# Two-stage masked cross-attention with output projection and layer normalisation

A Trainium2 kernel in raw Bass, and a series of changes to it. Each change is traced through the code, then its result is given.

The kernel runs eight chunks of 512 query rows through a single-head attention, a 16-head attention over 154 context keys, an output projection and a layer normalisation. Every engine walks the same periods of 16 steps, and `step_jobs` lists the numbered PE jobs of each step in three places. Jobs rotate through three PSUM banks: the PE raises `filled`, ACT raises `act_part` and the DVE raises `emptied`, and the waits on them are computed from the job number. Large operands are split into a high and a low part and multiplied as three products, while Pool scales the softmax rows and applies gamma and beta. SP issues the loads and stores, and semaphore counts alone order the engines.

## The inputs

The reference program's inputs, by name, type and shape:

~~~text
x: float32 [4, 1024, 256]
ctx_1024: float32 [4, 154, 256]
L0_xattn_Wq: float32 [256, 256]
L0_xattn_Wk: float32 [256, 256]
L0_xattn_Wv: float32 [256, 256]
L1_xattn_W_Q: float32 [256, 1024]
L1_xattn_W_K: float32 [256, 1024]
L1_xattn_W_V: float32 [256, 1024]
L1_xattn_W_O: float32 [1024, 256]
L1_xattn_ln_gamma: float32 [256]
L1_xattn_ln_beta: float32 [256]
~~~

## The kernel

This version passes the check below. Parts that the changes do not touch are left out, as marked.

~~~python
import concourse.bass as bass
from concourse import mybir
from contextlib import ExitStack
F32 = mybir.dt.float32
F32R = mybir.dt.float32r
ALU = mybir.AluOpType
ACT = mybir.ActivationFunctionType
AX = mybir.AxisListType
P = 128
B, S, J, D = 4, 1024, 154, 256
H, DK = 16, 64
KD = D // P
JT = J - P
TR = 32
JP = P + TR
JW = 192
CH = 512
NT = CH // P
NC = B * S // CH
G = 4
HG = H // G
NS = G * NT
PAIR = 2 * DK
EPS = 1e-5
MASKED = -1.0e9
ZEROED, BLANKED = 6, 5
BANKS = 3
PLACES = ("first", "mid", "last")
KV_STEPS = ((2, 5, 9, 13), (2, 6, 10, 14))
CTX_STEP, X_STEP = 0, 0
PROJECT_STEPS = (7, 8)
NORM_STEPS = (4, 6)
def step_jobs(c, s):
    own, prev, nxt = 0 <= c < NC, 1 <= c <= NC, -1 <= c < NC - 1
    second = c % 2 == 1
    b = c // 2
    at = {place: [] for place in PLACES}
    if nxt and second and s == 0:
        at["last"].append(("mix0", b + 1))
    if nxt and second and s == 1:
        at["last"].append(("values0", b + 1))
    if nxt:
        for kind, start in (("turn_y", 4), ("attend0", 3), ("turn_p0", 2), ("scores0", 1)):
            t, between = divmod(s - start, 2)
            if 0 <= t < NT and not between:
                at["mid"].append((kind, c + 1, t))
    if s % 2 == 0:
        g, pair = divmod(s // 2 - 2, 2)
        if g >= 0 and own:
            at["mid"].append(("attend", c, g, pair))
        if g < 0 and prev:
            at["mid"].append(("attend", c - 1, G + g, pair))
    else:
        g, pair = divmod((s + 5) // 2, 2)
        if g < G and own:
            at["first"].append(("queries", c, g, pair))
        if g >= G and nxt:
            at["first"].append(("queries", c + 1, g - G, pair))
    for half in range(2):
        g, r = divmod(s - PROJECT_STEPS[half], NT)
        if r == 0 and g >= 0 and own:
            at["last"].append(("project", c, g, half))
        if r == 0 and g < 0 and prev:
            at["last"].append(("project", c - 1, g + G, half))
    if s in KV_STEPS[second]:
        g = KV_STEPS[second].index(s)
        if second and nxt:
            at["last"].append(("keys", b + 1, g))
        if not second and own:
            at["last"].append(("values", b, g))
    return at
SETUP_JOBS = [("fold0",)]
BY_DVE_ALONE = ("attend0", "project")
def number_jobs():
    order = list(SETUP_JOBS)
    for c in range(-1, NC + 1):
        for s in range(NS):
            at = step_jobs(c, s)
            order += [job for place in PLACES for job in at[place]]
    return ({job: k for k, job in enumerate(order)},
            {job: k for k, job in enumerate(j for j in order if j[0] not in BY_DVE_ALONE)})
JOB, ACT_JOB = number_jobs()
def bank_of(job):
    return JOB[job] % BANKS
class Period:
    def __init__(self, c0, i=None):
        self.c, self.i = c0, i
    def at(self, count):
        base = count(self.c)
        if self.i is None:
            return base
        rise = count(self.c + 2) - base
        assert count(self.c + 4) == base + 2 * rise
        return base + self.i * rise if rise else base
    def moved(self, job, c):
        by = c - self.c
        if not by:
            return job
        if job[0] in ("keys", "values", "values0", "mix0"):
            by //= 2
        return (job[0], job[1] + by) + job[2:]
    def done(self, job):
        return self.at(lambda c: JOB[self.moved(job, c)] + 1)
    def done_act(self, job):
        return self.at(lambda c: ACT_JOB[self.moved(job, c)] + 1)
    @property
    def own(self):
        return 0 <= self.c < NC
    @property
    def next(self):
        return -1 <= self.c < NC - 1
    def scored(self, s):
        if s + 2 < NS:
            return (self.c, s + 2) if self.own else None
        return (self.c + 1, s + 2 - NS) if self.next else None
    def summed(self, s):
        if s + 1 < NS:
            return (self.c, s + 1) if self.own else None
        return (self.c + 1, s + 1 - NS) if self.next else None
    def splits_weights(self, s):
        second = self.c % 2 == 1
        if s + 1 in KV_STEPS[second] and (self.next if second else self.own):
            return KV_STEPS[second].index(s + 1)
        return None
    def splits_ctx(self, s):
        return s == CTX_STEP and self.c % 2 == 1 and self.next
    def splits_x(self, s):
        return s == X_STEP and self.next
def kv_job_before(c, w):
    b = c // 2
    if c % 2 == 1:
        return ("keys", b + 1, w - 1) if w else ("values", b, G - 1)
    return ("values", b, w - 1) if w else ("keys", b, G - 1)
def run_periods(engine, period):
    period(Period(-1))
    period(Period(0))
    with engine.Fori(0, (NC - 2) // 2) as i:
        period(Period(1, i))
        period(Period(2, i))
    period(Period(NC - 1))
    period(Period(NC))
def cross_attention(nc, xT, x, ctxT, wq0T, wk0T, wv0, wq, wk, wv, wo, gamma, beta, out):
    es = ExitStack()
    with es:
        def sb(name, shape, dt=F32):
            return es.enter_context(nc.sbuf_tensor(name, shape, dt))
        def sem(name):
            return es.enter_context(nc.semaphore(name))
        def split(name, shape):
            return sb(name + "_hi", shape, F32R), sb(name + "_lo", shape, F32R)
# ... lines 151 to 203 left out
        def raw_tail(k):
            return ctx_raw[:, k, P:JP].unsqueeze(1).broadcast_to([P, HG, TR])
        score_bank = [es.enter_context(nc.psum_tensor(f"scores{n}", [P, 512], F32)) for n in range(BANKS)]
        job_bank = [es.enter_context(nc.psum_tensor(f"job{n}", [P, 512], F32)) for n in range(BANKS)]
        turned_main = es.enter_context(nc.psum_tensor("turned_main", [P, 512], F32))
        turned_tail = es.enter_context(nc.psum_tensor("turned_tail", [P, 512], F32))
# ... lines 210 to 260 left out
        def _(sp):
            def ahead(value):
                return value if isinstance(value, int) else sp.snap(value)
            def period(per):
                c, second = per.c, per.c % 2 == 1
                w = wk_v if second else wv_v
                loads_kv = per.next if second else per.own
                place = {}
                if per.next:
                    place["x"] = ahead(per.at(lambda c: c + 2) % NC)
                if second and per.next:
                    place["ctx"] = ahead(per.at(lambda c: (c + 1) // 2 + 1) % B)
                if c >= 1:
                    place["out"] = [ahead(per.at(lambda c: 2 * (c - 1) + half)) for half in range(2)]
                for s in range(NS):
                    if s == 0 and loads_kv:
                        for g in range(2):
                            if c >= 0:
                                sp.wait_ge(wkv_lo, per.at(lambda c: G * (c + 1) - 2 + g + 1))
                            sp.dma_start(wkv_raw[:, g, :, :], w[g]).then_inc(wkv_in[g], 16)
                    if s == CTX_STEP + 1 and second and per.next:
                        sp.wait_ge(ctx_lo, per.at(lambda c: (c + 1) // 2 + 1))
                        sp.dma_start(ctx_raw[:, :, 0:J], ctx_v[place["ctx"]]).then_inc(ctx_in, 16)
                    if s == X_STEP + 1 and per.next:
                        sp.wait_ge(x_lo, per.at(lambda c: c + 2))
                        sp.dma_start(xT_raw[:, :, :], xT_v[place["x"]]).then_inc(xT_in, 16)
                    if s == 11 and per.next:
                        sp.wait_ge(emptied, per.done(("attend0", c + 1, NT - 1)))
                        sp.dma_start(x_rows[:, :, :], x_v[place["x"]]).then_inc(x_rows_in, 16)
                    g = per.splits_weights(s)
                    if g is not None and g < 2:
                        sp.wait_ge(wkv_lo, per.at(lambda c: G * (c + 1) + g + 1))
                        sp.dma_start(wkv_raw[:, g, :, :], w[g + 2]).then_inc(wkv_in[g], 16)
                    for half in range(2):
                        if c >= 1 and s == NORM_STEPS[half] + 2:
                            sp.wait_ge(shifted, per.at(lambda c: 2 * (c - 1) + half + 1))
                            sp.dma_start(out_v[place["out"][half]],
                                         normed[:, half, :, :]).then_inc(normed_free[half], 16)
                    if c == -1 and s == 1:
                        sp.dma_start(wq_raw, wq.rearrange("(k p) n -> p k n", p=P)).then_inc(wq_in, 16)
                        sp.dma_start(wo_raw, wo.rearrange("(k p) n -> p k n", p=P)).then_inc(wo_in, 16)
                if c == -1:
                    sp.dma_start(gamma_b[:, :], gamma.partition_broadcast(P)).then_inc(affine_in, 16)
                    sp.dma_start(beta_b[:, :], beta.partition_broadcast(P)).then_inc(affine_in, 16)
            for dst, src in ((wk0_raw, wk0T), (wq0_raw, wq0T), (wv0_raw, wv0)):
                sp.dma_start(dst, src.rearrange("(k p) n -> p k n", p=P)).then_inc(small_in, 16)
            sp.wait_ge(zeroed, 1)
            sp.dma_start(ctx_raw[:, :, 0:J], ctx_v[0]).then_inc(ctx_in, 16)
            sp.dma_start(xT_raw[:, :, :], xT_v[0]).then_inc(xT_in, 16)
            sp.dma_start(x_rows[:, :, :], x_v[0]).then_inc(x_rows_in, 16)
            run_periods(sp, period)
            for half in range(2):
                sp.wait_ge(normed_free[half], 16 * NC + 1)
            sp.wait_ge(xT_in, 16 * (NC + 1))
            sp.wait_ge(x_rows_in, 16 * (NC + 1))
            sp.wait_ge(ctx_in, 16 * (B + 1))
        @block.gpsimd
        def _(pool):
            for half in range(2):
                pool.memset(normed[:, half, :, :], 0.0).then_inc(normed_free[half], 1)
            pool.memset(probs[:, :, :], 0.0).then_inc(blanked, 1)
            for blank in (*v_tail, *keys):
                pool.memset(blank[:, :, :].bitcast(F32), 0.0).then_inc(blanked, 1)
            pool.wait_ge(zeroed, 3)
            pool.affine_select(out=ident[:, :], in_=ident[:, :], compare_op=ALU.not_equal, fill=1.0,
                               base=0, pattern=[[-1, P]], channel_multiplier=1).then_inc(shaped, 1)
            for t in range(2):
                pool.affine_select(out=mask[:, t, :], in_=mask[:, t, :], compare_op=ALU.is_ge,
                                   fill=MASKED, base=t * P, pattern=[[-1, J]],
                                   channel_multiplier=1).then_inc(shaped, 1)
            def affine(per, half):
                k = per.at(lambda c: 2 * (c - 1) + half + 1)
                pool.wait_ge(centred, k)
                pool.tensor_tensor(normed[:, half, :, :], normed[:, half, :, :],
                                   gamma_b[:, :].unsqueeze(1).broadcast_to([P, 2, D]), ALU.mult)\
                    .then_inc(scaled, 1)
                pool.wait_ge(scaled, k)
                pool.tensor_tensor(normed[:, half, :, :], normed[:, half, :, :],
                                   beta_b[:, :].unsqueeze(1).broadcast_to([P, 2, D]), ALU.add)\
                    .then_inc(shifted, 1)
            def period(per):
                for s in range(NS):
                    at = per.summed(s)
                    if at:
                        c1, s1 = at
                        by = c1 - per.c
                        t = s1 % NT
                        pool.wait_ge(inv_ready, per.at(lambda c: NS * (c + by) + s1 + 1))
                        if c1 > 0 or s1 >= 2:
                            pool.wait_ge(turned, per.at(lambda c: NS * (c + by) + s1 - 1))
                        o = HG * P
                        for dst, first, keys_in in ((probs[:, s1 % 2, 0:o], 0, P), (probs[:, s1 % 2, o:], P, JT)):
                            dst = dst.rearrange("p (h j) -> p h j", h=HG)[:, :, 0:keys_in]
                            last = pool.tensor_tensor(
                                dst, exps[:, s1 % 2, :, first:first + keys_in],
                                inv_sums[:, t, :].unsqueeze(2).broadcast_to([P, HG, keys_in]), ALU.mult)
                        last.then_inc(probs_ready, 1)
                    for half in range(2):
                        if per.c >= 1 and s == NORM_STEPS[half]:
                            pool.wait_ge(var_ready, per.at(lambda c: 2 * (c - 1) + half + 1))
                            pool.tensor_tensor(rstd[:, half, :], var_eps[:, half, :], minus_half[:, :],
                                               ALU.pow).then_inc(rstd_ready, 1)
                        if per.c >= 1 and s == NORM_STEPS[half] + 1:
                            if per.c == 1 and half == 0:
                                pool.wait_ge(affine_in, 32)
                            affine(per, half)
            run_periods(pool, period)
        @block.scalar
        def _(act):
            def copy(dst, src, scale=1.0):
                return act.activation(dst, src, ACT.Copy, scale=scale)
            def job(per, job, bank):
                kind = job[0]
                if kind in BY_DVE_ALONE:
                    return
                if kind != "scores0":
                    act.wait_ge(filled, per.done(job))
                if kind == "fold0":
                    last = copy(fold[0][:, :, :], bank[:, :].rearrange("p (k n) -> p k n", k=KD), 1.0 / 16)
# ... lines 380 to 384 left out
                elif kind == "scores0":
                    t = job[2]
                    act.wait_ge(max0_ready, per.at(lambda c: NT * (c + 1) + t + 1))
                    last = act.activation(exps0[:, t % 2, :], bank[:, 0:J], ACT.Exp,
                                          bias=neg_max0[:, t % 2:t % 2 + 1],
# ... lines 390 to 407 left out
                elif kind == "keys":
                    g = job[2]
                    src = bank[:, 0:2 * JW].rearrange("p (k n) -> p k n", k=2)
                    for a in range(2):
                        r = slice(a * DK, (a + 1) * DK)
                        last = copy(keys[0][r, 2 * g:2 * g + 2, a * J:(a + 1) * J], src[r, :, 0:J], 1.0 / 8)
                last.then_inc(act_part, 1)
            def jobs(per, s, place):
                for j in step_jobs(per.c, s)[place]:
                    job(per, j, job_bank[bank_of(j)])
            def period(per):
                for s in range(NS):
                    c, g, t = per.c, s // NT, s % NT
                    if c == -1 and s == 2:
                        act.wait_ge(blanked, BLANKED)
                    if c == -1 and s in (4, 12):
                        w, raw = (wq_s, wq_raw) if s == 4 else (wo_s, wo_raw)
                        act.wait_ge(wq_in if s == 4 else wo_in, 16)
                        copy(w[0][:, :, :].rearrange("p k n -> p (k n)"), raw).then_inc(setup_hi, 1)
                    if per.splits_ctx(s):
                        act.wait_ge(ctx_in, per.at(lambda c: 16 * ((c + 1) // 2 + 1)))
                        copy(ctx[0][:, :, :], ctx_raw[:, :, :])
                        for k in range(KD):
                            last = copy(ctx_tail[0][:, k, :, :], raw_tail(k))
                        last.then_inc(ctx_hi, 1)
                    if per.splits_x(s):
                        act.wait_ge(xT_in, per.at(lambda c: 16 * (c + 2)))
                        copy(xs[0][:, :, :], xT_raw[:, :, :]).then_inc(x_hi, 1)
                    w = per.splits_weights(s)
                    if w is not None:
                        if kv_job_before(c, w) in JOB:
                            act.wait_ge(filled, per.done(kv_job_before(c, w)))
                        act.wait_ge(wkv_in[w % 2], per.at(lambda c: 16 * (2 * (c + 1) + w // 2 + 1)))
                        copy(wkv[0][:, :, :], wkv_raw[:, w % 2, :, :]).then_inc(wkv_hi, 1)
                    jobs(per, s, "first")
                    if per.own:
                        act.wait_ge(turned, per.at(lambda c: NS * c + s + 1))
                        if c == 0 and s == 0:
                            act.wait_ge(setup_lo, 5)
                        if t == 0:
                            over = ("attend", c, g - 2, 1) if g >= 2 else ("attend", c - 1, g + 2, 1)
                            if over in JOB:
                                act.wait_ge(filled, per.done(over))
                        copy(pt_main[:, g % 2, :, t * P:(t + 1) * P],
                             turned_main[:, :].rearrange("p (h n) -> p h n", h=HG)).then_inc(main_out, 1)
                        if t == NT - 1:
                            over = ("attend", c, g - 1, 1) if g >= 1 else ("attend", c - 1, G - 1, 1)
                            if over in JOB:
                                act.wait_ge(filled, per.done(over))
                            copy(pt_tail[0][:, :], turned_tail[:, :]).then_inc(tail_hi, 1)
                    jobs(per, s, "mid")
                    if per.scored(s):
                        c1, s1 = per.scored(s)
                        by = c1 - c
                        t1 = s1 % NT
                        for pair in range(2):
                            u = 2 * s1 + pair
                            if pair == 0 and (c1 > 0 or s1 >= 2):
                                act.wait_ge(probs_ready, per.at(lambda c: NS * (c + by) + s1 - 1))
                            act.wait_ge(max_ready, per.at(lambda c: 2 * NS * (c + by) + u + 1))
                            for a in range(2):
                                h = 2 * pair + a
                                last = act.activation(
                                    exps[:, s1 % 2, h, :], score_bank[u % BANKS][:, a * J:(a + 1) * J],
                                    ACT.Exp, bias=neg_max[:, t1, h:h + 1], accum_out=sums[:, t1, h:h + 1])
                            last.then_inc(exp_ready, 1)
                    jobs(per, s, "last")
            act.wait_ge(small_in, 48)
            for dst, src in ((wk0_s[0], wk0_raw), (wq0_s[0], wq0_raw), (wv0_s[0][:, :, :], wv0_raw)):
                copy(dst, src).then_inc(setup_hi, 1)
            for j in SETUP_JOBS:
                job(Period(-1), j, job_bank[bank_of(j)])
            run_periods(act, period)
        @block.vector
        def _(dve):
            def lo(dst, whole, hi):
                return dve.tensor_tensor(dst, whole, hi.bitcast(F32), ALU.subtract)
            def lo_scaled(dst, whole, scale, hi):
                return dve.scalar_tensor_tensor(dst, whole, scale, hi.bitcast(F32), ALU.mult, ALU.subtract)
            def finish_scores0(per, s):
                for j in step_jobs(per.c, s)["mid"]:
                    if j[0] == "scores0":
# ... lines 490 to 495 left out
                        dve.tensor_scalar(
                            probs0[:, t, P:].rearrange("p (r j) -> p r j", j=TR)[:, :, 0:JT],
                            exps0[:, t, P:J].unsqueeze(1).broadcast_to([P, P // TR, JT]),
                            inv_sums0[:, t:t + 1], None, ALU.mult).then_inc(emptied, 1)
            def job(per, job, bank):
                kind = job[0]
                if kind in BY_DVE_ALONE or kind == "scores0":
                    dve.wait_ge(filled, per.done(job))
                else:
                    dve.wait_ge(act_part, per.done_act(job))
# ... lines 506 to 559 left out
            def tile_stats(per, half):
                dve.wait_ge(emptied, per.done(("project", per.c - 1, G - 1, half)))
                for t in range(2):
                    last = dve.bn_stats(stats[:, half, t, :], acc[:, 2 * half + t, :])
                last.then_inc(stats_ready, 1)
            def moments(per, half):
                for t in range(2):
                    last = dve.bn_aggr(mean_var[:, half, t, :], stats[:, half, t, :])
                last.then_inc(moments_ready, 1)
                dve.wait_ge(moments_ready, per.at(lambda c: 2 * (c - 1) + half + 1))
                dve.tensor_scalar(var_eps[:, half, :], mean_var[:, half, :, 1], EPS, None, ALU.add)\
                   .then_inc(var_ready, 1)
            def centre(per, half):
                dve.wait_ge(rstd_ready, per.at(lambda c: 2 * (c - 1) + half + 1))
                dve.wait_ge(normed_free[half], per.at(lambda c: 16 * (c - 1) + 1))
                for t in range(2):
                    last = dve.tensor_scalar(normed[:, half, t, :], acc[:, 2 * half + t, :],
                                             mean_var[:, half, t, 0:1], rstd[:, half, t:t + 1],
                                             ALU.subtract, ALU.mult)
                last.then_inc(centred, 1)
            def jobs(per, s, place):
                for j in step_jobs(per.c, s)[place]:
                    job(per, j, job_bank[bank_of(j)])
            def period(per):
                for s in range(NS):
                    c, g, t = per.c, s // NT, s % NT
                    if per.summed(s):
                        c1, s1 = per.summed(s)
                        by, t1 = c1 - c, s1 % NT
                        dve.wait_ge(exp_ready, per.at(lambda c: 2 * (NS * (c + by) + s1 + 1)))
                        dve.reciprocal(inv_sums[:, t1, :], sums[:, t1, :]).then_inc(inv_ready, 1)
                    if c == -1 and s == 2:
                        dve.wait_ge(blanked, BLANKED)
                    if c == -1 and s in (4, 12):
                        w, raw = (wq_s, wq_raw) if s == 4 else (wo_s, wo_raw)
                        dve.wait_ge(setup_hi, 4 if s == 4 else 5)
                        lo(w[1][:, :, :].rearrange("p k n -> p (k n)"), raw,
                           w[0][:, :, :].rearrange("p k n -> p (k n)")).then_inc(setup_lo, 1)
                    if per.splits_ctx(s):
                        dve.wait_ge(ctx_hi, per.at(lambda c: (c + 1) // 2 + 1))
                        lo(ctx[1][:, :, :], ctx_raw[:, :, :], ctx[0][:, :, :])
                        for k in range(KD):
                            last = lo(ctx_tail[1][:, k, :, :], raw_tail(k), ctx_tail[0][:, k, :, :])
                        last.then_inc(ctx_lo, 1)
                    if per.splits_x(s):
                        dve.wait_ge(x_hi, per.at(lambda c: c + 2))
                        lo(xs[1][:, :, :], xT_raw[:, :, :], xs[0][:, :, :]).then_inc(x_lo, 1)
                    w = per.splits_weights(s)
                    if w is not None:
                        dve.wait_ge(wkv_hi, per.at(lambda c: G * (c + 1) + w + 1))
                        lo(wkv[1][:, :, :], wkv_raw[:, w % 2, :, :], wkv[0][:, :, :]).then_inc(wkv_lo, 1)
                    for half in range(2):
                        if c >= 1 and s == NORM_STEPS[half]:
                            tile_stats(per, half)
                            dve.wait_ge(stats_ready, per.at(lambda c: 2 * (c - 1) + half + 1))
                    jobs(per, s, "first")
                    for half in range(2):
                        if c >= 1 and s == NORM_STEPS[half] + 1:
                            centre(per, half)
                    if per.own and t == NT - 1:
                        dve.wait_ge(tail_hi, per.at(lambda c: G * c + g + 1))
                        lo(pt_tail[1][:, :], turned_tail[:, :], pt_tail[0][:, :]).then_inc(tail_lo, 1)
                    jobs(per, s, "mid")
                    for half in range(2):
                        if c >= 1 and s == NORM_STEPS[half]:
                            moments(per, half)
                    if per.scored(s):
                        c1, s1 = per.scored(s)
                        by, t1 = c1 - c, s1 % NT
                        for pair in range(2):
                            u = 2 * s1 + pair
                            two = score_bank[u % BANKS][:, 0:2 * J].rearrange("p (h j) -> p h j", h=2)
                            dve.wait_ge(scores_ready, per.at(lambda c: 2 * NS * (c + by) + u + 1))
                            if c1 % 2 == 0 and t1 < 2:
                                if c1 == 0 and s1 == 0 and pair == 0:
                                    dve.wait_ge(shaped, 3)
                                dve.tensor_tensor(two, two, mask[:, t1, :].unsqueeze(1).broadcast_to([P, 2, J]),
                                                  ALU.add).then_inc(masked, 1)
                                dve.wait_ge(masked, per.at(
                                    lambda c: 4 * G * ((c + by) // 2) + 4 * (s1 // NT) + 2 * t1 + pair + 1))
                            dve.tensor_reduce(neg_max[:, t1, 2 * pair:2 * pair + 2], two, AX.X, ALU.max,
# ... lines 641 to 649 left out
            for n, (dst, src, hi) in enumerate(((wk0_s[1], wk0_raw, wk0_s[0]), (wq0_s[1], wq0_raw, wq0_s[0]),
                                                (wv0_s[1][:, :, :], wv0_raw, wv0_s[0][:, :, :]))):
                dve.wait_ge(setup_hi, n + 1)
                lo(dst, src, hi).then_inc(setup_lo, 1)
            for j in SETUP_JOBS:
                job(Period(-1), j, job_bank[bank_of(j)])
            run_periods(dve, period)
        @block.tensor
        def _(pe):
            def product(dst, left, right, start=True, stop=True):
                n = len(left)
                for k in range(n):
                    (lh, ll), (rh, rl) = left[k], right[k]
                    for m, (a, b) in enumerate(((lh, rh), (lh, rl), (ll, rh))):
                        last = nc.tensor.matmul(dst, a, b, start=start and k == 0 and m == 0,
                                                stop=stop and k == n - 1 and m == 2,
                                                skip_group_check=not (start and stop))
                return last
            def tiles(pair, cols, *lead):
                return [tuple(part[(slice(None), *lead, k, cols)] for part in pair) for k in range(KD)]
            def job(per, job, bank):
                kind = job[0]
                if JOB[job] >= BANKS:
                    pe.wait_ge(emptied, per.at(lambda c: JOB[per.moved(job, c)] - BANKS + 1))
                if kind == "fold0":
                    pe.wait_ge(setup_lo, 2)
                    for k in range(KD):
                        last = product(bank[:, k * D:(k + 1) * D],
                                       [tuple(w[:, kk, k * P:(k + 1) * P] for w in wk0_s) for kk in range(KD)],
                                       [tuple(w[:, kk, :] for w in wq0_s) for kk in range(KD)])
                elif kind == "values0":
                    if per.c == -1:
                        pe.wait_ge(setup_lo, 3)
                    product(bank[:, 0:D], tiles(ctx, slice(0, P)), tiles(wv0_s, slice(0, D)))
                    last = product(bank[:, D:2 * D], [tuple(part[:, k, :, :].rearrange("p h j -> p (h j)") for part in ctx_tail) for k in range(KD)], tiles(wv0_s, slice(0, D)))
                elif kind == "mix0":
                    if per.c == -1:
                        pe.wait_ge(emptied, JOB[("fold0",)] + 1)
                    pe.wait_ge(ctx_lo, per.at(lambda c: (c + 1) // 2 + 1))
                    for k in range(KD):
                        last = product(bank[:, k * JW:(k + 1) * JW], tiles(fold, slice(k * P, (k + 1) * P)),
                                       tiles(ctx, slice(0, JW)))
                elif kind == "scores0":
                    t = job[2]
                    if t == 0:
                        pe.wait_ge(x_lo, per.at(lambda c: c + 2))
                        if job[1] % 2 == 0:
                            pe.wait_ge(emptied, per.done(("mix0", job[1] // 2)))
                    last = product(bank[:, 0:JW], tiles(xs, slice(t * P, (t + 1) * P)), tiles(mix, slice(0, JW)))
                elif kind == "turn_p0":
                    t = job[2]
                    pe.wait_ge(emptied, per.done(("scores0", job[1], t)))
                    if per.c == -1 and t == 0:
                        pe.wait_ge(shaped, 1)
                    nc.tensor.transpose(bank[:, 0:P], probs0[:, t % 2, 0:P], ident[:, :])
                    last = nc.tensor.transpose(bank[:, P:2 * P], probs0[:, t % 2, P:2 * P], ident[:, :])
                elif kind == "attend0":
                    pe.wait_ge(emptied, per.done(("turn_p0", job[1], job[2])))
                    dst = bank[:, 0:D]
                    product(dst, [(pt0[0][:, 0:P], pt0[1][:, 0:P])], [(v0[0][:, :], v0[1][:, :])], stop=False)
                    for part in range(2):
                        last = nc.tensor.matmul(dst, pt0[part][:, P:2 * P], v0_tail[:, :], start=False,
                                                stop=part == 1, skip_group_check=True)
                elif kind == "turn_y":
                    t, par = job[2], job[1] % 2
                    pe.wait_ge(emptied, per.done(("attend0", job[1], t)))
                    for k in range(KD):
                        last = nc.tensor.transpose(bank[:, k * P:(k + 1) * P],
                                                   y_rows[:, par, t, k * P:(k + 1) * P], ident[:, :])
                elif kind == "queries":
                    g, pair, par = job[2], job[3], job[1] % 2
                    if g == 0 and pair == 0:
                        if per.c == -1:
                            pe.wait_ge(setup_lo, 4)
                        pe.wait_ge(emptied, per.done(("turn_y", job[1], NT - 1)))
                    col = (2 * g + pair) * PAIR
                    last = product(bank[:, :], tiles(wq_s, slice(col, col + PAIR)),
                                   tiles(yT, slice(0, CH), par))
                elif kind in ("keys", "values"):
                    b, g = job[1], job[2]
                    pe.wait_ge(wkv_lo, per.at(lambda c: G * (c + 1) + g + 1))
                    if kind == "keys":
                        for pair in range(2):
# ... lines 733 to 738 left out
                elif kind == "attend":
                    c, g, pair = job[1], job[2], job[3]
                    by = c - per.c
                    if pair == 0:
                        pe.wait_ge(main_out, per.at(lambda c: NS * (c + by) + NT * (g + 1)))
                        pe.wait_ge(tail_lo, per.at(lambda c: G * (c + by) + g + 1))
                        if c % 2 == 0:
                            pe.wait_ge(emptied, per.done(("values", c // 2, g)))
                    r = slice(pair * DK, (pair + 1) * DK)
                    product(bank[:, :], [(v_tail[0][r, g, :], v_tail[1][r, g, :])],
# ... lines 749 to 755 left out
                elif kind == "project":
                    c, g, half = job[1], job[2], job[3]
                    by = c - per.c
                    pe.wait_ge(emptied, per.done(("attend", c, g, 1)))
                    if c == 0 and g == 0 and half == 0:
                        pe.wait_ge(setup_lo, 5)
                    for t in range(2):
                        col = (2 * half + t) * P
                        last = product(bank[:, t * D:(t + 1) * D],
                                       [tuple(x[:, g % 2, pair, col:col + P] for x in cT) for pair in range(2)],
                                       [tuple(w[:, 2 * g + pair, :] for w in wo_s) for pair in range(2)])
                last.then_inc(filled, 1)
            def jobs(per, s, place):
                for j in step_jobs(per.c, s)[place]:
                    job(per, j, job_bank[bank_of(j)])
            def turn(per, s):
                g, t = s // NT, s % NT
                pe.wait_ge(probs_ready, per.at(lambda c: NS * c + s + 1))
                if per.c > 0 or s > 0:
                    pe.wait_ge(main_out, per.at(lambda c: NS * c + s))
                for h in range(HG):
                    nc.tensor.transpose(turned_main[:, h * P:(h + 1) * P], probs[:, s % 2, h * P:(h + 1) * P], ident[:, :])
                if t == 0 and (per.c > 0 or g > 0):
                    pe.wait_ge(tail_lo, per.at(lambda c: G * c + g))
                nc.tensor.transpose(turned_tail[:, t * P:(t + 1) * P], probs[:, s % 2, HG * P:], ident[:, :])\
                  .then_inc(turned, 1)
            def scores(per, s):
                c1, s1 = per.scored(s)
                by, g, t = c1 - per.c, s1 // NT, s1 % NT
                if t == 0:
                    pe.wait_ge(emptied, per.done(("queries", c1, g, 1)))
                    if c1 % 2 == 0:
                        pe.wait_ge(emptied, per.done(("keys", c1 // 2, g)))
                for pair in range(2):
                    u = 2 * s1 + pair
                    reuse = 2 if u < 2 else BANKS
                    if c1 > 0 or u >= BANKS:
                        pe.wait_ge(exp_ready, per.at(lambda c: 2 * NS * (c + by) + u - reuse + 1))
                    product(score_bank[u % BANKS][:, 0:2 * J],
                            [tuple(q[:, g % 2, pair, t * P:(t + 1) * P] for q in qT)],
                            [tuple(k[:, 2 * g + pair, :] for k in keys)]).then_inc(scores_ready, 1)
            def period(per):
                for s in range(NS):
                    jobs(per, s, "first")
                    if per.own:
                        turn(per, s)
                    jobs(per, s, "mid")
                    if per.scored(s):
                        scores(per, s)
                    jobs(per, s, "last")
            pe.wait_ge(zeroed, ZEROED)
            for j in SETUP_JOBS:
                job(Period(-1), j, job_bank[bank_of(j)])
            run_periods(pe, period)
_NAMES = ("xT", "x", "ctxT", "wq0T", "wk0T", "wv0", "wq", "wk", "wv", "wo", "gamma", "beta")
def kernel(**inputs):
# ... lines 812 to 824 left out
    for name in _NAMES:
        a = np.ascontiguousarray(layouts[name])
        arrays[name + "_dram"] = a
        args.append(nc.dram_tensor(name + "_dram", a.shape, mybir.dt.from_np(a.dtype), kind="ExternalInput").ap())
    args.append(nc.dram_tensor("out_dram", (B * S, D), F32, kind="ExternalOutput").ap())
# ... lines 830 to 833 left out
~~~

## The check

Each version is built for the chip and then run in the instruction-level simulator with its race detector on. The run must end, and the outputs must be finite and agree with the reference within bounds. A version can fail by a data race (a PSUM bank conflict among them), a semaphore race, a deadlock, NaN or inf, wrong values, a read of memory that it has not written, or a refusal by the build. The simulator fills memory that was never written with NaN and refuses most reads of bytes that still belong to an earlier tile.

## Change 1, to the kernel above

~~~diff
--- before.py
+++ after.py
@@ -328,6 +328,8 @@
                 pool.affine_select(out=mask[:, t, :], in_=mask[:, t, :], compare_op=ALU.is_ge,
                                    fill=MASKED, base=t * P, pattern=[[-1, J]],
                                    channel_multiplier=1).then_inc(shaped, 1)
+            def lo(dst, whole, hi):
+                return pool.tensor_tensor(dst, whole, hi.bitcast(F32), ALU.subtract)
             def affine(per, half):
                 k = per.at(lambda c: 2 * (c - 1) + half + 1)
                 pool.wait_ge(centred, k)
@@ -340,6 +342,13 @@
                     .then_inc(shifted, 1)
             def period(per):
                 for s in range(NS):
+                    if per.splits_x(s):
+                        pool.wait_ge(xT_in, per.at(lambda c: 16 * (c + 2)))
+                    w = per.splits_weights(s)
+                    if w is not None:
+                        if kv_job_before(per.c, w) in JOB:
+                            pool.wait_ge(filled, per.done(kv_job_before(per.c, w)))
+                        pool.wait_ge(wkv_in[w % 2], per.at(lambda c: 16 * (2 * (c + 1) + w // 2 + 1)))
                     at = per.summed(s)
                     if at:
                         c1, s1 = at
@@ -355,6 +364,14 @@
                                 dst, exps[:, s1 % 2, :, first:first + keys_in],
                                 inv_sums[:, t, :].unsqueeze(2).broadcast_to([P, HG, keys_in]), ALU.mult)
                         last.then_inc(probs_ready, 1)
+                    if per.splits_x(s):
+                        pool.tensor_copy(xs[0][:, :, :], xT_raw[:, :, :]).then_inc(x_hi, 1)
+                        pool.wait_ge(x_hi, per.at(lambda c: c + 2))
+                        lo(xs[1][:, :, :], xT_raw[:, :, :], xs[0][:, :, :]).then_inc(x_lo, 1)
+                    if w is not None:
+                        pool.tensor_copy(wkv[0][:, :, :], wkv_raw[:, w % 2, :, :]).then_inc(wkv_hi, 1)
+                        pool.wait_ge(wkv_hi, per.at(lambda c: G * (c + 1) + w + 1))
+                        lo(wkv[1][:, :, :], wkv_raw[:, w % 2, :, :], wkv[0][:, :, :]).then_inc(wkv_lo, 1)
                     for half in range(2):
                         if per.c >= 1 and s == NORM_STEPS[half]:
                             pool.wait_ge(var_ready, per.at(lambda c: 2 * (c - 1) + half + 1))
@@ -430,15 +447,6 @@
                         for k in range(KD):
                             last = copy(ctx_tail[0][:, k, :, :], raw_tail(k))
                         last.then_inc(ctx_hi, 1)
-                    if per.splits_x(s):
-                        act.wait_ge(xT_in, per.at(lambda c: 16 * (c + 2)))
-                        copy(xs[0][:, :, :], xT_raw[:, :, :]).then_inc(x_hi, 1)
-                    w = per.splits_weights(s)
-                    if w is not None:
-                        if kv_job_before(c, w) in JOB:
-                            act.wait_ge(filled, per.done(kv_job_before(c, w)))
-                        act.wait_ge(wkv_in[w % 2], per.at(lambda c: 16 * (2 * (c + 1) + w // 2 + 1)))
-                        copy(wkv[0][:, :, :], wkv_raw[:, w % 2, :, :]).then_inc(wkv_hi, 1)
                     jobs(per, s, "first")
                     if per.own:
                         act.wait_ge(turned, per.at(lambda c: NS * c + s + 1))
@@ -601,13 +609,6 @@
                         for k in range(KD):
                             last = lo(ctx_tail[1][:, k, :, :], raw_tail(k), ctx_tail[0][:, k, :, :])
                         last.then_inc(ctx_lo, 1)
-                    if per.splits_x(s):
-                        dve.wait_ge(x_hi, per.at(lambda c: c + 2))
-                        lo(xs[1][:, :, :], xT_raw[:, :, :], xs[0][:, :, :]).then_inc(x_lo, 1)
-                    w = per.splits_weights(s)
-                    if w is not None:
-                        dve.wait_ge(wkv_hi, per.at(lambda c: G * (c + 1) + w + 1))
-                        lo(wkv[1][:, :, :], wkv_raw[:, w % 2, :, :], wkv[0][:, :, :]).then_inc(wkv_lo, 1)
                     for half in range(2):
                         if c >= 1 and s == NORM_STEPS[half]:
                             tile_stats(per, half)
~~~

The high and low splits of `xs` and `wkv` move from the ACT and DVE queues to Pool, with their input waits ahead of each step's `probs` products. Two things are to be checked: whether every PE read of `xs` by `scores0` ends before Pool's next overwrite, and whether Pool's waits on `filled`, `xT_in` and `wkv_in` never depend on `probs` that Pool has yet to write.

`scores0` reads `xs` at steps 1, 3, 5 and 7, and Pool overwrites it at step 0 of the next period. There `per.summed(0)` is `(c, 1)`, so Pool first waits for `inv_ready` at `NS * c + 2`. That count rests on `exp_ready`, `max_ready` and `scores_ready` for query step 1, whose `scores` the PE queued at step 15, behind all four `scores0`. The Trainium skill ("TensorE: Matmul & The Clock Gate") states that MATMULs complete in program order, so the reads have ended. Period -1 has no earlier reader.

`turn` at step s needs `probs` through s, which Pool writes at step s-1. Splits fall at steps 1, 4, 8, 12 or 1, 5, 9, 13, and `kv_job_before` names a job at least two steps earlier: at step 4 the job of step 2, when `probs` through 4 are written.

`xT_in` follows the previous period's `x_lo`, and `wkv_in` the `wkv_lo` two slices back. SP's waits ahead of those loads concern steps Pool has passed. No circle closes.

Verdict: it passes the check.

Result: the version passed the check.

## Change 2, to the kernel above

~~~diff
--- before.py
+++ after.py
@@ -27,9 +27,9 @@
 BANKS = 3
 PLACES = ("first", "mid", "last")
 KV_STEPS = ((2, 5, 9, 13), (2, 6, 10, 14))
-CTX_STEP, X_STEP = 0, 0
+CTX_STEP, X_STEP = 0, 1
 PROJECT_STEPS = (7, 8)
-NORM_STEPS = (4, 6)
+NORM_STEPS = (4, 5)
 def step_jobs(c, s):
     own, prev, nxt = 0 <= c < NC, 1 <= c <= NC, -1 <= c < NC - 1
     second = c % 2 == 1
~~~

The split of `xs` moves one step later, and the second half's normalisation moves one step earlier, along with the loads and stores tied to them. Two things are to be checked: whether `tile_stats` for the second half reads `acc` only after its last `project` is added, and whether `scores0` at step 1 reads `xs` only after that step's split has raised `x_lo`.

For half 1, `divmod(s - PROJECT_STEPS[half], NT)` gives (-1, 0) at step 4, so the previous chunk's last `project` stands in the last place of step 4. `tile_stats` now runs at step 5 and waits for `emptied` at that job's number plus one. The DVE empties the job itself one step earlier, so the wait covers the final addition and ends. `centre` for half 1 reads `acc` at step 6, before the next chunk's `project` at step 8. At step 5 the DVE raises `centred` for half 0 before `moments` of half 1, the order in which Pool waits for them.

ACT and the DVE run `splits_x` at step 1 ahead of the first and mid jobs, and `scores0` is a mid job. For `t == 0` the PE waits for `x_lo` at `c + 2`, and the DVE raises it once a period from period -1, after `x_hi` at `c + 2`. ACT's copy needs `xT_in` at `16 * (c + 2)`, loaded a period ahead. ACT has by then passed the `filled` wait of `queries` at step 11, numbered after the last `scores0`, so old reads have ended.

Verdict: it passes the check.

Result: the version passed the check.

## Change 3, to the kernel above

~~~diff
--- before.py
+++ after.py
@@ -26,10 +26,11 @@
 ZEROED, BLANKED = 6, 5
 BANKS = 3
 PLACES = ("first", "mid", "last")
-KV_STEPS = ((2, 5, 9, 13), (2, 6, 10, 14))
+KV_STEPS = ((2, 6, 10, 14), (2, 6, 10, 14))
 CTX_STEP, X_STEP = 0, 0
-PROJECT_STEPS = (7, 8)
-NORM_STEPS = (4, 6)
+FIRST_QUERIES = (12, 13)
+PROJECT_STEPS = (8, 9)
+NORM_STEPS = (5, 7)
 def step_jobs(c, s):
     own, prev, nxt = 0 <= c < NC, 1 <= c <= NC, -1 <= c < NC - 1
     second = c % 2 == 1
@@ -44,18 +45,20 @@
             t, between = divmod(s - start, 2)
             if 0 <= t < NT and not between:
                 at["mid"].append((kind, c + 1, t))
-    if s % 2 == 0:
-        g, pair = divmod(s // 2 - 2, 2)
+    if s % 2 == 1:
+        g, pair = divmod((s - 5) // 2, 2)
         if g >= 0 and own:
-            at["mid"].append(("attend", c, g, pair))
+            at["first"].append(("attend", c, g, pair))
         if g < 0 and prev:
-            at["mid"].append(("attend", c - 1, G + g, pair))
+            at["first"].append(("attend", c - 1, G + g, pair))
     else:
-        g, pair = divmod((s + 5) // 2, 2)
+        g, pair = divmod((s + 6) // 2, 2)
         if g < G and own:
             at["first"].append(("queries", c, g, pair))
-        if g >= G and nxt:
+        if g > G and nxt:
             at["first"].append(("queries", c + 1, g - G, pair))
+    if s in FIRST_QUERIES and nxt:
+        at["first"].append(("queries", c + 1, 0, FIRST_QUERIES.index(s)))
     for half in range(2):
         g, r = divmod(s - PROJECT_STEPS[half], NT)
         if r == 0 and g >= 0 and own:
@@ -680,12 +683,12 @@
                 elif kind == "values0":
                     if per.c == -1:
                         pe.wait_ge(setup_lo, 3)
+                    pe.wait_ge(ctx_lo, per.at(lambda c: (c + 1) // 2 + 1))
                     product(bank[:, 0:D], tiles(ctx, slice(0, P)), tiles(wv0_s, slice(0, D)))
                     last = product(bank[:, D:2 * D], [tuple(part[:, k, :, :].rearrange("p h j -> p (h j)") for part in ctx_tail) for k in range(KD)], tiles(wv0_s, slice(0, D)))
                 elif kind == "mix0":
                     if per.c == -1:
                         pe.wait_ge(emptied, JOB[("fold0",)] + 1)
-                    pe.wait_ge(ctx_lo, per.at(lambda c: (c + 1) // 2 + 1))
                     for k in range(KD):
                         last = product(bank[:, k * JW:(k + 1) * JW], tiles(fold, slice(k * P, (k + 1) * P)),
                                        tiles(ctx, slice(0, JW)))
~~~

The steps of `attend`, `queries`, `values`, `project` and the normalisation are rearranged, and the `ctx_lo` wait moves from `mix0` to `values0`. Two things are to be checked: whether the first PE job to read a new `ctx` is ordered after the DVE's `ctx_lo` increment, and whether each `attend` reads `pt_main` and `pt_tail` after they are filled and before they are overwritten.

Step 0 of period -1 queues `mix0` and step 1 queues `values0`, so `mix0` is the first reader of `ctx`. Its job number is 1, below `BANKS`, and its one wait is for `emptied` at 1, which stands for `fold0`. ACT's queue holds three setup copies, the `fold0` copy and then `copy(ctx[0][:, :, :], ctx_raw[:, :, :])`. For `fold0` the DVE waits for `act_part` at 1, so `emptied` covers ACT through the `fold0` copy and no further. The first matmul of `mix0`, `(lh, rh)`, reads `ctx[0]` with nothing ordering it after ACT's write. The `ctx_lo` wait comes two jobs later, after `scores0`.

`attend` for group g stands at steps 4g+5 and 4g+7. Its first pair waits for `main_out` at `NS * c + 4 * (g + 1)` and for `tail_lo`, both raised from step 4g+3. `pt_main[:, g % 2]` is rewritten at step 4g+8 and `pt_tail` at 4g+7, each behind `filled` for the second pair. That place holds; the unordered read of `ctx[0]` remains.

Verdict: it fails with a data race.

Result: the version failed with a data race.

~~~text
RaceCondition: Single-core race (core 0)
READ(ctx_hi) without proper synchronization with prior op WRITE(ctx_hi) which is Activation instruction #5, but this READ is only synchronized with Activation instructions through #4.
Prior Instruction I-641 : ACT Activation wait:S[ctx_in]>=16 out=[dt.float32r@ctx_hi_set:[[384, 128], [1, 384]]] in=[dt.float32@ctx_raw_set:[[384, 128], [1, 384]], 0, 1, 0] func=ActivationFunctionType.Copy 
Current Instruction I-3555 :  PE Matmult wait:S[emptied]>=1 out=[dt.float32@job1_set:[[512, 128], [1, 192]]] in=[dt.float32r@ctx_hi_set:[[384, 128], [1, 192]], dt.float32r@fold_hi_set:[[512, 128], [1, 128]]] start_tensor_calc=True stop_tensor_calc=False tile_size=(128, 128) tile_position=(0, 0) 
~~~

## Change 4, to the kernel above

~~~diff
--- before.py
+++ after.py
@@ -26,10 +26,11 @@
 ZEROED, BLANKED = 6, 5
 BANKS = 3
 PLACES = ("first", "mid", "last")
-KV_STEPS = ((2, 5, 9, 13), (2, 6, 10, 14))
+KV_STEPS = ((2, 6, 10, 14), (2, 6, 10, 14))
 CTX_STEP, X_STEP = 0, 0
-PROJECT_STEPS = (7, 8)
-NORM_STEPS = (4, 6)
+FIRST_QUERIES = (12, 13)
+PROJECT_STEPS = (8, 9)
+NORM_STEPS = (5, 7)
 def step_jobs(c, s):
     own, prev, nxt = 0 <= c < NC, 1 <= c <= NC, -1 <= c < NC - 1
     second = c % 2 == 1
@@ -44,18 +45,20 @@
             t, between = divmod(s - start, 2)
             if 0 <= t < NT and not between:
                 at["mid"].append((kind, c + 1, t))
-    if s % 2 == 0:
-        g, pair = divmod(s // 2 - 2, 2)
+    if s % 2 == 1:
+        g, pair = divmod((s - 5) // 2, 2)
         if g >= 0 and own:
-            at["mid"].append(("attend", c, g, pair))
+            at["first"].append(("attend", c, g, pair))
         if g < 0 and prev:
-            at["mid"].append(("attend", c - 1, G + g, pair))
+            at["first"].append(("attend", c - 1, G + g, pair))
     else:
-        g, pair = divmod((s + 5) // 2, 2)
+        g, pair = divmod((s + 6) // 2, 2)
         if g < G and own:
             at["first"].append(("queries", c, g, pair))
-        if g >= G and nxt:
+        if g > G and nxt:
             at["first"].append(("queries", c + 1, g - G, pair))
+    if s in FIRST_QUERIES and nxt:
+        at["first"].append(("queries", c + 1, 0, FIRST_QUERIES.index(s)))
     for half in range(2):
         g, r = divmod(s - PROJECT_STEPS[half], NT)
         if r == 0 and g >= 0 and own:
~~~

`attend` moves to the front of odd steps and `queries` mostly to even ones, while the `values`, `project` and normalisation steps shift to match. Two things are to be checked: whether each `queries` job refills its half of `qT` only after the last `scores` read of it, and whether `attend` and ACT's copies into `pt_main` and `pt_tail` stay ordered without waiting on each other in a cycle.

`scores` for group g run at PE steps 4g-2 to 4g+1, so reads of the four groups end at steps 1, 5, 9 and 13. The jobs that refill the same half, `g % 2`, start at step 2 for group 2, step 6 for group 3, and steps 12 and 14 for groups 0 and 1 of the next chunk. Each stands behind the last read in the PE's queue. MATMULs complete in program order, as the Trainium skill states in "TensorE: Matmul & The Clock Gate", and ACT waits for `filled` of the `queries` job, so refilling follows the reads. The second pairs, at steps 13, 0, 4 and 8, precede the `scores` that wait for them at 14, 2, 6 and 10.

`attend` stands at steps 4g+5 and 4g+7. It waits for `main_out` and `tail_lo` of step 4g+3, which need PE work only through the first place and `turn` of that step. ACT rewrites `pt_tail` at 4g+7 and `pt_main[:, g % 2]` at 4g+8, behind `filled` for the second pair, which the PE issues before `turn` of 4g+7. Every wait points backwards.

Verdict: it passes the check.

Result: the version passed the check.

## Change 5, on top of change 1

~~~diff
--- before.py
+++ after.py
@@ -615,15 +615,14 @@
                             dve.wait_ge(stats_ready, per.at(lambda c: 2 * (c - 1) + half + 1))
                     jobs(per, s, "first")
                     for half in range(2):
+                        if c >= 1 and s == NORM_STEPS[half]:
+                            moments(per, half)
                         if c >= 1 and s == NORM_STEPS[half] + 1:
                             centre(per, half)
                     if per.own and t == NT - 1:
                         dve.wait_ge(tail_hi, per.at(lambda c: G * c + g + 1))
                         lo(pt_tail[1][:, :], turned_tail[:, :], pt_tail[0][:, :]).then_inc(tail_lo, 1)
                     jobs(per, s, "mid")
-                    for half in range(2):
-                        if c >= 1 and s == NORM_STEPS[half]:
-                            moments(per, half)
                     if per.scored(s):
                         c1, s1 = per.scored(s)
                         by, t1 = c1 - c, s1 % NT
~~~

The DVE's call to `moments` moves from after the mid jobs to before them, in the loop that also calls `centre`. Two things are to be checked: whether `bn_aggr` still reads `stats` only after the `stats_ready` wait for the same half, and whether `var_ready` and `rstd_ready` keep their order for each half, so that Pool and `centre` use the right `var_eps` and `rstd`.

`tile_stats(per, half)` runs at `s == NORM_STEPS[half]`, and `dve.wait_ge(stats_ready, ...)` for `2 * (c - 1) + half + 1` follows it at once. Both stand ahead of `jobs(per, s, "first")`, and `moments` now comes after those jobs. `bn_aggr` of the half is therefore still behind the wait for its own `bn_stats`.

With `NORM_STEPS` at (4, 6), `moments` runs at steps 4 and 6 and `centre` at 5 and 7. Each half has one call, so `var_ready` goes 1, 2 in period 1, and Pool waits for exactly those counts at steps 4 and 6. Pool raises `rstd_ready` after reading `var_eps`, and `centre` waits for the same count.

Rewrites of a half come one period later. For half 0 the DVE has by then waited at step 7 for `rstd_ready`, which Pool raised after the `centred` wait in `affine` of half 0. For half 1 it has waited at step 5 for the new period's `rstd_ready`, raised after `affine` of half 1. Old reads of `mean_var` and `var_eps` are thus ordered before the writes.

Verdict: it passes the check.

Result: the version passed the check.

## Change 6, on top of change 2

~~~diff
--- before.py
+++ after.py
@@ -36,9 +36,8 @@
     b = c // 2
     at = {place: [] for place in PLACES}
     if nxt and second and s == 0:
+        at["mid"].append(("values0", b + 1))
         at["last"].append(("mix0", b + 1))
-    if nxt and second and s == 1:
-        at["last"].append(("values0", b + 1))
     if nxt:
         for kind, start in (("turn_y", 4), ("attend0", 3), ("turn_p0", 2), ("scores0", 1)):
             t, between = divmod(s - start, 2)
@@ -47,9 +46,9 @@
     if s % 2 == 0:
         g, pair = divmod(s // 2 - 2, 2)
         if g >= 0 and own:
-            at["mid"].append(("attend", c, g, pair))
+            at["first"].append(("attend", c, g, pair))
         if g < 0 and prev:
-            at["mid"].append(("attend", c - 1, G + g, pair))
+            at["first"].append(("attend", c - 1, G + g, pair))
     else:
         g, pair = divmod((s + 5) // 2, 2)
         if g < G and own:
@@ -424,6 +423,12 @@
                         w, raw = (wq_s, wq_raw) if s == 4 else (wo_s, wo_raw)
                         act.wait_ge(wq_in if s == 4 else wo_in, 16)
                         copy(w[0][:, :, :].rearrange("p k n -> p (k n)"), raw).then_inc(setup_hi, 1)
+                    w = per.splits_weights(s)
+                    if w is not None:
+                        if kv_job_before(c, w) in JOB:
+                            act.wait_ge(filled, per.done(kv_job_before(c, w)))
+                        act.wait_ge(wkv_in[w % 2], per.at(lambda c: 16 * (2 * (c + 1) + w // 2 + 1)))
+                        copy(wkv[0][:, :, :], wkv_raw[:, w % 2, :, :]).then_inc(wkv_hi, 1)
                     if per.splits_ctx(s):
                         act.wait_ge(ctx_in, per.at(lambda c: 16 * ((c + 1) // 2 + 1)))
                         copy(ctx[0][:, :, :], ctx_raw[:, :, :])
@@ -433,12 +438,6 @@
                     if per.splits_x(s):
                         act.wait_ge(xT_in, per.at(lambda c: 16 * (c + 2)))
                         copy(xs[0][:, :, :], xT_raw[:, :, :]).then_inc(x_hi, 1)
-                    w = per.splits_weights(s)
-                    if w is not None:
-                        if kv_job_before(c, w) in JOB:
-                            act.wait_ge(filled, per.done(kv_job_before(c, w)))
-                        act.wait_ge(wkv_in[w % 2], per.at(lambda c: 16 * (2 * (c + 1) + w // 2 + 1)))
-                        copy(wkv[0][:, :, :], wkv_raw[:, w % 2, :, :]).then_inc(wkv_hi, 1)
                     jobs(per, s, "first")
                     if per.own:
                         act.wait_ge(turned, per.at(lambda c: NS * c + s + 1))
@@ -595,6 +594,10 @@
                         dve.wait_ge(setup_hi, 4 if s == 4 else 5)
                         lo(w[1][:, :, :].rearrange("p k n -> p (k n)"), raw,
                            w[0][:, :, :].rearrange("p k n -> p (k n)")).then_inc(setup_lo, 1)
+                    w = per.splits_weights(s)
+                    if w is not None:
+                        dve.wait_ge(wkv_hi, per.at(lambda c: G * (c + 1) + w + 1))
+                        lo(wkv[1][:, :, :], wkv_raw[:, w % 2, :, :], wkv[0][:, :, :]).then_inc(wkv_lo, 1)
                     if per.splits_ctx(s):
                         dve.wait_ge(ctx_hi, per.at(lambda c: (c + 1) // 2 + 1))
                         lo(ctx[1][:, :, :], ctx_raw[:, :, :], ctx[0][:, :, :])
@@ -614,6 +617,8 @@
                             dve.wait_ge(stats_ready, per.at(lambda c: 2 * (c - 1) + half + 1))
                     jobs(per, s, "first")
                     for half in range(2):
+                        if c >= 1 and s == NORM_STEPS[half]:
+                            moments(per, half)
                         if c >= 1 and s == NORM_STEPS[half] + 1:
                             centre(per, half)
                     if per.own and t == NT - 1:
~~~

`values0` moves ahead of `mix0` into step 0, `attend` moves to the first place, the `wkv` split precedes the `ctx` split, and a `moments` call is added after the first jobs. Two things are to be checked: whether `values0` reads `ctx` and `ctx_tail` only after `ctx_lo` covers them, and whether `moments_ready` and `var_ready` rise once per half, as their waits count.

In period -1 the job after `fold0` is now `values0`, in the mid place of step 0, with number 1, below `BANKS`. Its one wait is `pe.wait_ge(setup_lo, 3)`, for the three small weights. The `ctx_lo` wait stands in `mix0`, the next job. ACT must wait for `filled` of `fold0`, copy `fold[0]`, and wait for `ctx_in` before it issues `copy(ctx[0][:, :, :], ctx_raw[:, :, :])`. The PE goes from `fold0` to `values0` without any of these. Its first matmul there takes `lh` from `ctx[0]`, which ACT's first split has yet to write.

`moments` is now called after the first jobs and again after the mid jobs. `moments_ready` and `var_ready` rise twice per half, while waits count `2 * (c - 1) + half + 1`. The DVE also keeps both `lo` calls for `wkv[1]`, so `wkv_lo` rises twice per slice. These are further faults, but `moments` needs `c >= 1` and the first `wkv` split stands at step 1, whereas `values0` reads `ctx[0]` at step 0 of period -1.

Verdict: it reads memory that it has not written, or goes out of bounds.

Result: the version read memory that it had not written, or went out of bounds.

~~~text
RuntimeError: Attempt to read data for sbuf tensor ctx_hi (id: 14) accessed memory that's uninitialized
~~~
